# A change to a kernel

A Trainium2 kernel in raw Bass. Each change is traced through the code before it is run; then its result is given, and at the end why.

## The inputs

From the reference program:

~~~python
kernel_name = 'mk_gnn_resnorm_d2_gnn_r64_6af5fe'
~~~

The reference program's inputs, by name, type and shape:

~~~text
x: float32 [512, 128]
src: int32 [16896]
dst: int32 [16896]
edge_type_3: int32 [16896]
edge_weight: float32 [16896]
L0_gnn_conv1_wih: float32 [512, 128]
L0_gnn_conv1_whh: float32 [512, 128]
L0_gnn_conv1_bih: float32 [512]
L0_gnn_conv1_bhh: float32 [512]
L0_gnn_conv1_wl: float32 [128, 128]
L0_gnn_conv1_bl: float32 [128]
L0_gnn_conv1_wr: float32 [128, 128]
L0_gnn_conv2_wih: float32 [512, 128]
L0_gnn_conv2_whh: float32 [512, 128]
L0_gnn_conv2_bih: float32 [512]
L0_gnn_conv2_bhh: float32 [512]
L0_gnn_conv2_wl: float32 [128, 128]
L0_gnn_conv2_bl: float32 [128]
L0_gnn_conv2_wr: float32 [128, 128]
L1_gnn_weight: float32 [3, 128, 128]
~~~

## The kernel

This version passes the check below. Parts that the changes do not touch are left out, as marked.

~~~python
from contextlib import ExitStack
import numpy as np
import concourse.bass as bass
from concourse import mybir
F32 = mybir.dt.float32
F16 = mybir.dt.float16
I32 = mybir.dt.int32
ACT = mybir.ActivationFunctionType
ALU = mybir.AluOpType
P = 128
H_SCALE = 2.0 ** 8
W_SCALE = 2.0 ** 7
G_SCALE = H_SCALE * W_SCALE
EPS = 1e-5
LO = 32
WARM = 6
GATE_I, GATE_F, GATE_G, GATE_O = range(4)
BANKS = ((GATE_I, GATE_F), (GATE_G, GATE_O))
def build_program(nc, x, src, rel, turned_x, src_by_step, step_columns, src_cols, rel_cols, dst_cols, norm_cols,
                  turned_wih, turned_whh, turned_lin, bih, bhh, bl, rgcn_w, out):
    N, C = x.shape
    E = src.shape[0]
    T = E // N
    NR = rgcn_w.shape[0]
    K = N // P
    G = 4 * C
    HN = N // 2
    UN = 4
    IT = (T - 1) // UN
    SPAN = (T - 1) // 2
    DIRECT = (1, 1 + SPAN)
    DEEP = 5
    RUNS = (SPAN - 1) // DEEP
    SLOTS = DEEP * K
    fetched = [(l, t) for l in range(2) for t in range(1, T) if t not in DIRECT]
    TILES = E // P
    NPE, NG = 4, 8
    NM = NPE + NG
    GR = NM // 2
    BLOCKS = TILES // NM
    PT = BLOCKS * NPE
    GT = BLOCKS * NG
    AHEAD = 4
    NB = NR * K
    assert C == P and RUNS * DEEP == SPAN - 1 and TILES == PT + GT and N == G and NM == NB and NM <= SLOTS
    gate_table = [nc.dram_tensor(f"gate_table{l}", (N, 2 * G), F16, kind="Internal").ap() for l in range(2)]
    msg_table = nc.dram_tensor("msg_table", (N, NR * C), F32, kind="Internal").ap()
    msg_rows = msg_table.rearrange("n (r c) -> (n r) c", c=C)
    code_table = nc.dram_tensor("code_table", (PT, P), F16, kind="Internal").ap()
    with ExitStack() as ctx:
        early = ctx.enter_context(ExitStack())
        def sb_early(name, shape, dt):
            return early.enter_context(nc.sbuf_tensor(name, shape, dt))
        def sb(name, shape, dt):
            return ctx.enter_context(nc.sbuf_tensor(name, shape, dt))
        def sem(name):
            return ctx.enter_context(nc.semaphore(name))
        def pair(name):
            return [sem(f"{name}_{h}") for h in range(2)]
        gates = ctx.enter_context(nc.psum_tensor("gates", [P, 2, 2, 2 * HN], F32))
        work = ctx.enter_context(nc.psum_tensor("work", [P, 4, 512], F32))
        gate_bank = [gates[:, b // 2, b % 2, :] for b in range(4)]
        table_bank = [[gate_bank[2], gate_bank[3], work[:, 2, :], work[:, 3, :]],
                      [work[:, 0, :], work[:, 1, :], work[:, 3, :], gate_bank[2]]]
        sum_bank = [work[:, b, 0:HN] for b in (3, 2)]
        whhT = [sb_early(f"whhT{l}", [P, G], F32) for l in range(2)]
        lin_in = sb_early("lin_in", [P, 4, C], F32)
        src0_in = sb_early("src0_in", [P, N], I32)
        src_direct = sb_early("src_direct", [P, 2, N], I32)
        src_direct16 = sb_early("src_direct16", [P, 2, N], F16)
        bias_in = sb_early("bias_in", [1, 2, 2, G], F32)
        bias_sum = sb_early("bias_sum", [1, 2, G], F32)
        early.close()
        code_onehot = sb("code_onehot", [P, 2, NB, NPE * P], F16)
        msg_hi = sb("msg_hi", [P, AHEAD, GR, C], F16)
        x_nodes = sb("x_nodes", [P, K, C], F32)
        bias_parts = sb("bias_parts", [LO + 1, 2, G], F16)
        bl1_col = sb("bl1_col", [P, 1], F32)
        bl2_row = sb("bl2_row", [1, C], F32)
        rgcn_sb = sb("rgcn_sb", [P, NR, C], F32)
        src_steps = sb("src_steps", [P, T, K], I32)
        src_edges = sb("src_edges", [P, GT], I32)
        rel_edges = sb("rel_edges", [P, GT], I32)
        msg_index = sb("msg_index", [P, GT], I32)
        src_tiles = sb("src_tiles", [PT, P], I32)
        rel_tiles = sb("rel_tiles", [PT, P], I32)
        code_tiles = sb("code_tiles", [PT, P], F16)
        dst_edges = sb("dst_edges", [P, TILES], I32)
        norm_edges = sb("norm_edges", [P, TILES], F32)
        dst_f = sb("dst_f", [P, TILES], F32)
        ident = sb("ident", [P, P], F32)
        ident_scaled = sb("ident_scaled", [P, P], F16)
        ones_row = sb("ones_row", [1, P], F32)
        ones16 = sb("ones16", [LO + 1, P], F16)
        zeros16 = sb("zeros16", [P, 512], F16)
        node_iota_i = sb("node_iota_i", [P, N], I32)
        node_iota = sb("node_iota", [P, N], F16)
        block_iota_i = sb("block_iota_i", [P, NB], I32)
        block_iota = sb("block_iota", [P, NB], F32)
        xT = sb("xT", [P, N], F32)
        wihT = [sb(f"wihT{l}", [P, G], F32) for l in range(2)]
        whh_hi = [sb(f"whh_hi{l}", [P, G], F16) for l in range(2)]
        whh_lo = [sb(f"whh_lo{l}", [P, G], F16) for l in range(2)]
        linT = sb("linT", [P, 4, C], F32)
        src0_row = sb("src0_row", [P, N], F16)
        src_onehot = sb("src_onehot", [P, 3, K, N], F16)
        table_sb = sb("table_sb", [P, K, 2, G], F16)
# ... lines 108 to 115 left out
        h_full = sb("h_full", [P, 2, HN], F32)
        h_hi = sb("h_hi", [P, 2, HN], F16)
        h_lo = sb("h_lo", [P, 2, HN], F16)
        h1T = sb("h1T", [P, N], F32)
        y = sb("y", [P, K, C], F32)
        stats = sb("stats", [P, K, 6], F32)
        mean_var = sb("mean_var", [P, K, 2], F32)
        var_eps = sb("var_eps", [P, K], F32)
        std = sb("std", [P, K], F32)
        rstd = sb("rstd", [P, K], F32)
        x2 = sb("x2", [P, K, C], F32)
        x2T = sb("x2T", [P, N], F32)
        table2_sb = sb("table2_sb", [P, K, NR * C], F32)
        table2_hi = sb("table2_hi", [P, K, NR * C], F16)
        table2_lo = sb("table2_lo", [P, K, NR * C], F16)
        edge_rows = sb("edge_rows", [P, 2, NG, C], F32)
        msg_full = sb("msg_full", [P, 2, GR, C], F32)
        msg_lo = sb("msg_lo", [P, AHEAD, GR, C], F16)
# ... lines 134 to 136 left out
        result = sb("result", [P, K, C], F32)
        x_loaded = sem("x_loaded")
# ... lines 139 to 144 left out
        bl_loaded = sem("bl_loaded")
        rgcn_loaded = sem("rgcn_loaded")
        nodes_loaded = sem("nodes_loaded")
# ... lines 148 to 174 left out
        o_ready = pair("o_ready")
# ... lines 176 to 180 left out
        h_lo_ready = pair("h_lo_ready")
        sage_done = sem("sage_done")
        h1T_ready = sem("h1T_ready")
        ln = sem("ln")
        ln_std = sem("ln_std")
        x2_ready = sem("x2_ready")
        x2_turned = sem("x2_turned")
        x2T_ready = sem("x2T_ready")
        msg_projected = sem("msg_projected")
        msg_taken = sem("msg_taken")
        msg_stored = sem("msg_stored")
        table2_hi_ready = sem("table2_hi_ready")
        table2_lo_ready = sem("table2_lo_ready")
        edge_rows_in = [[sem(f"edge_rows_in{b}_{n}") for n in range(NG)] for b in range(2)]
# ... lines 195 to 202 left out
        agg_turned = sem("agg_turned")
        result_ready = sem("result_ready")
        result_stored = sem("result_stored")
        def tiles_of(c):
            by_pe, by_pool = [(True, n) for n in range(NPE)], [(False, n) for n in range(NG)]
            return by_pe + by_pool if c else by_pool + by_pe
        def edge_column(c, m):
            by_pe, n = tiles_of(c)[m]
            column = c * NPE + n if by_pe else PT + c * NG + n
            return slice(column, column + 1)
        def gathered(c, n):
            return gate_bank[2 * (c % 2) + n // 2][:, n % 2 * C:(n % 2 + 1) * C]
        def groups():
            return ((k, *divmod(k, 2)) for k in range(2 * BLOCKS))
        def steps_done(l, t):
            return l * T + t + 1
        def store_half(engine, h):
            engine.wait_ge(result_ready, 2 * (h + 1))
            engine.dma_start(out[h * HN:(h + 1) * HN, :].rearrange("(k p) c -> p k c", p=P),
                             result[:, 2 * h:2 * (h + 1), :]).then_inc(result_stored, 16)
        block = ctx.enter_context(nc.Block())
        @block.sync
        def _(sp):
            def store_chunk(l, k):
                sp.wait_ge(table_lo, l * K + k + 1)
                sp.dma_start(gate_table[l][k * P:(k + 1) * P, :],
                             table_sb[:, k, :, :].rearrange("p a g -> p (a g)")).then_inc(table_stored, 16)
            sp.dma_start(xT[:, :], turned_x).then_inc(x_loaded, 16)
            sp.dma_start(src0_in[:, :], src_by_step[0, :].partition_broadcast(P)).then_inc(src0_loaded, 16)
            sp.dma_start(bias_in[:, 0, 0, :], bih[0].rearrange("(a g) -> a g", a=1)).then_inc(bias_loaded[0], 16)
            sp.dma_start(src_steps[:, :, :], step_columns).then_inc(src_loaded, 16)
            sp.dma_start(whhT[0][:, :], turned_whh[0]).then_inc(whh_loaded[0], 16)
            sp.dma_start(lin_in[:, :, :], turned_lin).then_inc(lin_loaded, 16)
            for e, t in enumerate(DIRECT):
                sp.dma_start(src_direct[:, e, :], src_by_step[t, :].partition_broadcast(P)
                             ).then_inc(src_direct_loaded, 16)
            sp.dma_start(wihT[1][:, :], turned_wih[1]).then_inc(wih_loaded[1], 16)
            sp.dma_start(whhT[1][:, :], turned_whh[1]).then_inc(whh_loaded[1], 16)
            sp.dma_start(bias_in[:, 1, 0, :], bih[1].rearrange("(a g) -> a g", a=1)).then_inc(bias_loaded[1], 16)
            sp.dma_start(bias_in[:, 1, 1, :], bhh[1].rearrange("(a g) -> a g", a=1)).then_inc(bias_loaded[1], 16)
            sp.dma_start(bl1_col[:, :], bl[0].rearrange("(p a) -> p a", a=1)).then_inc(bl_loaded, 16)
            sp.dma_start(bl2_row[:, :], bl[1].rearrange("(a c) -> a c", a=1)).then_inc(bl_loaded, 16)
            for k in range(K):
                store_chunk(0, k)
            sp.dma_start(rgcn_sb[:, :, :], rgcn_w.rearrange("r i o -> i r o")).then_inc(rgcn_loaded, 16)
            sp.dma_start(x_nodes[:, :, :], x.rearrange("(k p) c -> p k c", p=P)).then_inc(nodes_loaded, 16)
            for buf, a in ((src_tiles, src), (rel_tiles, rel)):
                sp.dma_start(buf[:, :], a[0:PT * P].rearrange("(t p) -> t p", p=P)).then_inc(edges_loaded, 16)
            for buf, a in ((src_edges, src_cols[:, PT:]), (rel_edges, rel_cols[:, PT:]),
                           (dst_edges, dst_cols), (norm_edges, norm_cols)):
                sp.dma_start(buf[:, :], a).then_inc(edges_loaded, 16)
            sp.wait_ge(code_computed, 1)
            sp.dma_start(code_table, code_tiles[:, :]).then_inc(code_stored, 16)
            sp.wait_ge(code_stored, 16)
            for c in range(BLOCKS):
                sp.wait_ge(h_full_ready[0], T // 4 + 2 * c)
                sp.dma_start(code[:, c * NPE * P:(c + 1) * NPE * P],
                             code_table[c * NPE:(c + 1) * NPE, :].rearrange("t p -> (t p)").partition_broadcast(P)
                             ).then_inc(code_loaded, 16)
            for k in range(K):
                store_chunk(1, k)
            for k in range(K):
                sp.wait_ge(msg_taken, k + 1)
                sp.dma_start(msg_table[k * P:(k + 1) * P, :], table2_sb[:, k, :]).then_inc(msg_stored, 16)
            store_half(sp, 0)
            sp.wait_ge(result_stored, 32)
        @block.gpsimd
        def _(pool):
            pool.memset(ident[:, :], 0.0).then_inc(ident_ready, 1)
            pool.wait_ge(ident_ready, 1)
            pool.affine_select(out=ident[:, :], in_=ident[:, :], compare_op=ALU.not_equal, fill=1.0, base=0,
                               pattern=[[-1, P]], channel_multiplier=1).then_inc(ident_ready, 1)
            pool.iota(node_iota_i[:, :], pattern=[[1, N]], base=0, channel_multiplier=0).then_inc(iota_ready, 1)
            pool.iota(block_iota_i[:, :], pattern=[[P, NB]], base=0, channel_multiplier=1).then_inc(iota_ready, 1)
            pool.wait_ge(iota_ready, 2)
            pool.tensor_copy(block_iota[:, :], block_iota_i[:, :]).then_inc(iota_ready, 1)
            pool.wait_ge(src_loaded, 16)
            for turn, (l, t) in enumerate(fetched):
                j = turn % DEEP
                if turn == 0 or fetched[turn - 1][0] != l:
                    pool.wait_ge(table_stored, 16 * K * (l + 1))
                if turn >= DEEP:
                    pool.wait_ge(gates1[1], steps_done(*fetched[turn - DEEP]))
                for k in range(K):
                    pool.indirect_dma_start(
                        rows[:, j * K + k, :, :].rearrange("p a g -> p (a g)"), None, gate_table[l],
                        bass.IndirectOffsetOnAxis(src_steps[:, t, k:k + 1], axis=0)
                        ).then_inc(rows_in[j * K + k], 16)
            pool.wait_ge(edge_ready, 2)
            pool.wait_ge(msg_stored, 16 * K)
            for c in range(BLOCKS):
                if c >= 1:
                    pool.wait_ge(pe_gathered, c * NPE)
                for n in range(NG):
                    if c >= 2:
                        pool.wait_ge(msg_full_ready, (c - 2) * NM + tiles_of(c - 2).index((False, n)) + 1)
                    pool.indirect_dma_start(
                        edge_rows[:, c % 2, n, :], None, msg_rows,
                        bass.IndirectOffsetOnAxis(msg_index[:, c * NG + n:c * NG + n + 1], axis=0)
                        ).then_inc(edge_rows_in[c % 2][n], 16)
        @block.scalar
        def _(act):
# ... lines 305 to 307 left out
            def table_parts(l):
                if l == 1:
                    act.wait_ge(table_stored, 16 * K)
                for k in range(K):
                    act.wait_ge(projected, l * K + k + 1)
                    act.activation(table_sb[:, k, 0, :], table_bank[l][k], ACT.Copy).then_inc(table_hi, 1)
            table_parts(0)
            def tanh_of_cell(h, counted):
                act.wait_ge(c_ready[h], counted)
                act.activation(tanh_c[:, h, :], cell[:, h, :], ACT.Tanh).then_inc(tanh_ready[h], 1)
            def high_of_h(h, counted):
                act.wait_ge(h_full_ready[h], counted)
                act.activation(h_hi[:, h, :], h_full[:, h, :], ACT.Copy).then_inc(h_hi_ready[h], 1)
            def gates_i_f(h, counted, scale):
                act.wait_ge(gates0[h], counted)
                act.activation(act_if[:, h, :], gates[:, h, 0, :], ACT.Sigmoid, scale=scale).then_inc(if_ready[h], 1)
            def gate_g(h, counted, scale):
                act.wait_ge(gates1[h], counted)
                act.activation(act_g[:, h, :], gates[:, h, 1, 0:HN], ACT.Tanh, scale=scale).then_inc(g_ready[h], 1)
            def gate_o(h, scale):
                act.activation(act_o[:, h, :], gates[:, h, 1, HN:], ACT.Sigmoid, scale=scale).then_inc(o_ready[h], 1)
            for l in range(2):
                gates_i_f(0, l * T + 1, 1.0)
# ... lines 331 to 334 left out
                if l == 0:
                    act.wait_ge(lin_loaded, 16)
                    for a, scale in enumerate((1 / H_SCALE, 1.0) * 2):
                        act.activation(linT[:, a, :], lin_in[:, a, :], ACT.Copy, scale=scale).then_inc(lin_ready, 1)
                gates_i_f(1, l * T + 1, 1.0)
                gate_g(1, l * T + 1, 1.0)
# ... lines 341 to 354 left out
                        tanh_of_cell(1, now)
                def sage_relu(h):
                    act.wait_ge(sage_done, h + 1)
                    act.activation(h1T[:, h * HN:(h + 1) * HN], work[:, 2, h * HN:(h + 1) * HN], ACT.Relu,
                                   bias=bl1_col[:, :]).then_inc(h1T_ready, 1)
                if l == 0:
                    act.wait_ge(bl_loaded, 32)
                    sage_relu(0)
                    sage_relu(1)
                    table_parts(1)
            act.preload_act_table(ACT.Sqrt)
            def norm_std(which):
                act.wait_ge(ln, which * (2 * K + 4) + 2 * K + 3)
                act.activation(std[:, :], var_eps[:, :], ACT.Sqrt).then_inc(ln_std, 1)
            norm_std(0)
            for k in range(K):
                act.wait_ge(x2_turned, k + 1)
                act.activation(x2T[:, k * P:(k + 1) * P], work[:, k, 0:P], ACT.Copy).then_inc(x2T_ready, 1)
            for k in range(0, K, 2):
                act.wait_ge(msg_projected, k + 1)
                if k >= 2:
                    act.wait_ge(msg_taken, k)
                act.activation(table2_sb[:, k, :], gate_bank[k][:, 0:NR * C], ACT.Copy).then_inc(msg_taken, 1)
            for k in range(K):
                act.wait_ge(msg_taken, k + 1)
                act.activation(table2_hi[:, k, :], table2_sb[:, k, :], ACT.Copy).then_inc(table2_hi_ready, 1)
            for k, c, g in groups():
                if k >= 2:
                    act.wait_ge(msg_lo_ready, k - 1)
                for m in range(g * GR, (g + 1) * GR):
# ... lines 385 to 389 left out
                    act.activation(msg_full[:, k % 2, m - g * GR, :], gathered(c, n) if by_pe else edge_rows[:, c % 2, n, :],
                                   ACT.Copy, scale=norm_edges[:, edge_column(c, m)]).then_inc(msg_full_ready, 1)
                if k >= AHEAD:
                    act.wait_ge(msg_free, k - AHEAD + 1)
                act.wait_ge(msg_full_ready, (k + 1) * GR)
                act.activation(msg_hi[:, k % AHEAD, :, :], msg_full[:, k % 2, :, :], ACT.Copy).then_inc(msg_hi_ready, 1)
            act.wait_ge(msg_free, 2 * BLOCKS)
            for h in range(2):
# ... lines 398 to 402 left out
        def _(dve):
            def split_whh(l):
                dve.wait_ge(whh_loaded[l], 16)
                dve.tensor_scalar(whh_hi[l][:, :], whhT[l][:, :], W_SCALE, None,
                                  op0=ALU.mult).then_inc(whh_ready, 1)
                dve.wait_ge(whh_ready, 2 * l + 1)
                dve.scalar_tensor_tensor(whh_lo[l][:, :], whhT[l][:, :], W_SCALE, whh_hi[l][:, :],
                                         op0=ALU.mult, op1=ALU.subtract).then_inc(whh_ready, 1)
            def table_parts(l):
                for k in range(K):
                    dve.wait_ge(table_hi, l * K + k + 1)
                    dve.tensor_tensor(table_sb[:, k, 1, :], table_bank[l][k], table_sb[:, k, 0, :],
                                      ALU.subtract).then_inc(table_lo, 1)
            def split_bias(l):
                dve.wait_ge(bias_loaded[l], 32)
                dve.tensor_tensor(bias_sum[:, l, :], bias_in[:, l, 0, :], bias_in[:, l, 1, :],
                                  ALU.add).then_inc(bias_ready, 1)
                dve.wait_ge(bias_zeroed, 1)
                dve.wait_ge(bias_ready, 3 * l + 1)
                dve.tensor_copy(bias_parts[0:1, l, :], bias_sum[:, l, :]).then_inc(bias_ready, 1)
                dve.wait_ge(bias_ready, 3 * l + 2)
                dve.tensor_tensor(bias_parts[LO:LO + 1, l, :], bias_sum[:, l, :], bias_parts[0:1, l, :],
                                  ALU.subtract).then_inc(bias_ready, 1)
            dve.memset(zeros16[:, :], 0.0).then_inc(warm_ready, 1)
            dve.memset(ones16[:, :], 1.0)
            dve.memset(bias_parts[:, :, :], 0.0).then_inc(bias_zeroed, 1)
            dve.memset(ones_row[:, :], 1.0)
            split_bias(0)
            dve.wait_ge(src0_loaded, 16)
            dve.tensor_copy(src0_row[:, :], src0_in[:, :]).then_inc(src0_row_ready, 1)
            dve.wait_ge(iota_ready, 3)
            dve.wait_ge(src0_row_ready, 1)
            for b in range(K):
                dve.tensor_scalar(src_onehot[:, 0, b, :], src0_row[:, :], block_iota[:, b:b + 1], None,
                                  op0=ALU.is_equal).then_inc(src0_ready, 1)
            dve.wait_ge(ident_ready, 2)
            dve.tensor_scalar(ident_scaled[:, :], ident[:, :], G_SCALE, None, op0=ALU.mult).then_inc(ident16_ready, 1)
            table_parts(0)
            def direct_onehot(e):
                for b in range(K):
                    ins = dve.tensor_scalar(src_onehot[:, 1 + e, b, :], src_direct16[:, e, :], block_iota[:, b:b + 1],
                                            G_SCALE, op0=ALU.is_equal, op1=ALU.mult)
                ins.then_inc(direct_ready[e], 1)
# ... lines 446 to 449 left out
            def prepare_edges():
                dve.tensor_copy(node_iota[:, :], node_iota_i[:, :])
                dve.wait_ge(edges_loaded, 96)
                dve.scalar_tensor_tensor(code_tiles[:, :], rel_tiles[:, :], float(N), src_tiles[:, :],
                                         op0=ALU.mult, op1=ALU.add).then_inc(code_computed, 1)
                dve.tensor_copy(dst_f[:, :], dst_edges[:, :]).then_inc(edge_ready, 1)
                dve.scalar_tensor_tensor(msg_index[:, :], src_edges[:, :], float(NR), rel_edges[:, :],
                                         op0=ALU.mult, op1=ALU.add).then_inc(edge_ready, 1)
            def build_code(c, b):
                dve.tensor_scalar(code_onehot[:, c % 2, b, :], code[:, c * NPE * P:(c + 1) * NPE * P],
                                  block_iota[:, b:b + 1], None, op0=ALU.is_equal).then_inc(code_onehot_ready, 1)
            def new_h(h, counted):
                dve.wait_ge(tanh_ready[h], counted)
                dve.scalar_tensor_tensor(h_full[:, h, :], act_o[:, h, :], H_SCALE, tanh_c[:, h, :],
                                         op0=ALU.mult, op1=ALU.mult).then_inc(h_full_ready[h], 1)
            def low_of_h(h, counted):
                dve.wait_ge(h_hi_ready[h], counted)
                dve.tensor_tensor(h_lo[:, h, :], h_full[:, h, :], h_hi[:, h, :], ALU.subtract
                                  ).then_inc(h_lo_ready[h], 1)
            def first_cell(h):
                dve.wait_ge(g_ready[h], l * T + 1)
                dve.tensor_tensor(cell[:, h, :], act_if[:, h, 0:HN], act_g[:, h, :], ALU.mult).then_inc(c_ready[h], 1)
            def build_codes(blocks):
                if l == 1:
                    for b in blocks:
                        build_code(0, b)
            for l in range(2):
# ... lines 477 to 483 left out
                    split_whh(0)
                    split_bias(1)
                low_of_h(0, l * T + 1)
                build_codes(range(8, NB))
                first_cell(1)
                new_h(1, l * T + 1)
                if l == 0:
                    split_whh(1)
                    prepare_edges()
                    direct_onehot(1)
                def products(h):
                    dve.wait_ge(if_ready[h], now)
                    dve.tensor_tensor(prod_fc[:, h, :], act_if[:, h, HN:], cell[:, h, :], ALU.mult)
                    dve.wait_ge(g_ready[h], now)
                    dve.tensor_tensor(prod_ig[:, h, :], act_if[:, h, 0:HN], act_g[:, h, :], ALU.mult
                                      ).then_inc(ig_ready[h], 1)
                def new_cell(h):
                    dve.wait_ge(ig_ready[h], step)
                    dve.tensor_tensor(cell[:, h, :], prod_ig[:, h, :], prod_fc[:, h, :], ALU.add
                                      ).then_inc(c_ready[h], 1)
# ... lines 504 to 515 left out
                if l == 0:
                    table_parts(1)
            steps = [0]
            def link(ins):
                steps[0] += 1
                ins.then_inc(ln, 1)
            def layer_norm(which, summed, first, residual, dest, ready):
                for h in range(2):
                    chunks = (2 * h, 2 * h + 1)
                    dve.wait_ge(summed, first + h)
                    link(dve.tensor_tensor(y[:, 2 * h:2 * (h + 1), :], sum_bank[h].rearrange("p (k c) -> p k c", k=2),
                                           residual[:, 2 * h:2 * (h + 1), :], ALU.add))
                    dve.wait_ge(ln, steps[0])
                    for k in chunks:
                        link(dve.bn_stats(stats[:, k, :], y[:, k, :]))
                    for k in chunks:
                        dve.wait_ge(ln, steps[0] - 1)
                        link(dve.bn_aggr(mean_var[:, k, :], stats[:, k, :]))
                dve.wait_ge(ln, steps[0])
                link(dve.tensor_scalar(var_eps[:, :], mean_var[:, :, 1], EPS, None, op0=ALU.add))
                dve.wait_ge(ln_std, which + 1)
                link(dve.reciprocal(rstd[:, :], std[:, :]))
                dve.wait_ge(ln, steps[0])
                for k in range(K):
                    dve.tensor_scalar(dest[:, k, :], y[:, k, :], mean_var[:, k, 0:1], rstd[:, k:k + 1],
                                      op0=ALU.subtract, op1=ALU.mult).then_inc(ready, 1)
            dve.wait_ge(nodes_loaded, 16)
            layer_norm(0, sage_done, 3, x_nodes, x2, x2_ready)
            for k in range(1, K, 2):
                dve.wait_ge(msg_projected, k + 1)
                dve.wait_ge(msg_taken, k)
                dve.tensor_copy(table2_sb[:, k, :], gate_bank[k][:, 0:NR * C]).then_inc(msg_taken, 1)
            for k in range(K):
                dve.wait_ge(table2_hi_ready, k + 1)
                dve.tensor_tensor(table2_lo[:, k, :], table2_sb[:, k, :], table2_hi[:, k, :],
                                  ALU.subtract).then_inc(table2_lo_ready, 1)
            for b in range(NB):
                build_code(1, b)
            for k, c, g in groups():
                if k >= AHEAD:
                    dve.wait_ge(msg_free, k - AHEAD + 1)
                for m in range(g * GR, (g + 1) * GR):
                    dve.tensor_scalar(dst_onehot[c % 2 * NM + m], node_iota[:, :], dst_f[:, edge_column(c, m)], None,
                                      op0=ALU.is_equal).then_inc(onehot_ready, 1)
                    if c + 2 < BLOCKS:
                        if m == 0:
                            dve.wait_ge(pe_gathered, (c + 1) * NPE)
                        build_code(c + 2, m)
                dve.wait_ge(msg_hi_ready, k + 1)
                dve.tensor_tensor(msg_lo[:, k % AHEAD, :, :], msg_full[:, k % 2, :, :], msg_hi[:, k % AHEAD, :, :],
                                  ALU.subtract).then_inc(msg_lo_ready, 1)
            layer_norm(1, agg_turned, 1, x2, result, result_ready)
        @block.tensor
        def _(pe):
            def add_bias(l, k, first=False, last=False):
                return pe.matmul(table_bank[l][k], ones16[:, :], bias_parts[:, l, :], start=first, stop=last,
                                 skip_group_check=True)
            def project(l, inT, k, first=False, last=False):
                return pe.matmul(table_bank[l][k], inT[:, k * P:(k + 1) * P], wihT[l][:, :], start=first, stop=last,
                                 skip_group_check=True)
            def keep_warm(bank, n):
                for _ in range(n):
                    pe.matmul(bank, zeros16[:, 0:P], zeros16[:, :], start=True, stop=True)
            pe.wait_ge(warm_ready, 1)
            keep_warm(work[:, 0, :], WARM)
            def step0_gates(l, h, blocks):
                for k in blocks:
                    for b in range(2):
                        for q, gate in enumerate(BANKS[b]):
                            for part in range(2):
                                mm = pe.matmul(gates[:, h, b, q * HN:(q + 1) * HN],
                                               table_sb[:, k, part, gate * P:(gate + 1) * P],
                                               src_onehot[:, 0, k, h * HN:(h + 1) * HN],
                                               start=(k == 0 and q == 0 and part == 0),
                                               stop=(k == K - 1 and q == 1 and part == 1), skip_group_check=True)
                        if k == K - 1:
                            mm.then_inc((gates0, gates1)[b][h], 1)
            pe.wait_ge(x_loaded, 16)
            pe.wait_ge(wih_loaded[0], 16)
            for k in range(K):
                project(0, xT, k, first=True)
                pe.wait_ge(bias_ready, 3)
                add_bias(0, k, last=True).then_inc(projected, 1)
            pe.wait_ge(src0_ready, K)
            for k in range(K):
                pe.wait_ge(table_lo, k + 1)
                step0_gates(0, 0, (k,))
            step0_gates(0, 1, range(K))
            pe.wait_ge(ident16_ready, 1)
            pe.wait_ge(whh_ready, 2)
            pe.wait_ge(lin_ready, 4)
            pe.matmul(work[:, 2, :], linT[:, 1, :], xT[:, :], start=True, stop=False, skip_group_check=True)
            for l in range(2):
                hi, lo = whh_hi[l], whh_lo[l]
                def input_part(h, b):
                    for q, gate in enumerate(BANKS[b]):
                        for k in range(2):
                            for part in range(2):
                                mm = pe.matmul(gates[:, h, b, q * HN + k * P:q * HN + (k + 1) * P],
                                               rows[:, j * K + 2 * h + k, part, gate * P:(gate + 1) * P],
                                               ident_scaled[:, :], start=(q == 0 and k == 0 and part == 0),
                                               stop=False, skip_group_check=True)
                    return mm
                def products(h, b, weights, state, last=False):
                    for q, gate in enumerate(BANKS[b]):
                        for w in weights:
                            mm = pe.matmul(gates[:, h, b, q * HN:(q + 1) * HN], w[:, gate * P:(gate + 1) * P],
                                           state[:, h, :], start=False, stop=last and q == 1,
                                           skip_group_check=True)
                    return mm
                def recurrent(h, split):
                    pe.wait_ge(h_hi_ready[h], split)
                    products(h, 0, (hi, lo), h_hi)
                    pe.wait_ge(h_lo_ready[h], split)
                    products(h, 0, (hi,), h_lo, True).then_inc(gates0[h], 1)
                    products(h, 1, (hi, lo), h_hi)
                    products(h, 1, (hi,), h_lo, True).then_inc(gates1[h], 1)
                def direct_part(e, h, b):
                    for k in range(K):
                        for q, gate in enumerate(BANKS[b]):
                            for part in range(2):
                                pe.matmul(gates[:, h, b, q * HN:(q + 1) * HN],
                                          table_sb[:, k, part, gate * P:(gate + 1) * P],
                                          src_onehot[:, 1 + e, k, h * HN:(h + 1) * HN],
                                          start=(k == 0 and q == 0 and part == 0), stop=False, skip_group_check=True)
                for e, t in enumerate(DIRECT):
                    pe.wait_ge(direct_ready[e], 1)
                    for h in range(2):
                        pe.wait_ge(if_ready[h], l * T + t)
                        direct_part(e, h, 0)
                        pe.wait_ge(o_ready[h], l * T + t)
                        direct_part(e, h, 1)
                    for h in range(2):
                        recurrent(h, l * (T - h) + t)
                    with pe.Fori(0, RUNS) as i:
                        for j in range(DEEP):
                            before = i * DEEP + (l * T + t + j + 1)
                            for h in range(2):
# ... lines 654 to 656 left out
                                input_part(h, 0)
                                pe.wait_ge(o_ready[h], before)
                                input_part(h, 1)
                            for h in range(2):
                                recurrent(h, i * DEEP + (l * (T - h) + t + j + 1))
                def sage_node_major(h):
                    pe.wait_ge(h_full_ready[h], T * (l + 1))
                    for k in range(2):
                        mm = pe.matmul(sum_bank[h][:, k * P:(k + 1) * P], h_full[:, h, k * P:(k + 1) * P],
                                       linT[:, 2, :], start=False, stop=(k == 1), skip_group_check=True)
                    mm.then_inc(sage_done, 1)
                def sage_turned(h):
                    pe.wait_ge(h_full_ready[h], T * (l + 1))
                    pe.matmul(work[:, 2, h * HN:(h + 1) * HN], linT[:, 0, :], h_full[:, h, :], start=False, stop=True,
                              skip_group_check=True).then_inc(sage_done, 1)
                if l == 0:
                    pe.wait_ge(whh_ready, 4)
                    pe.wait_ge(bias_ready, 6)
# ... lines 675 to 678 left out
                    sage_turned(0)
                    pe.wait_ge(o_ready[1], T)
                    add_bias(1, K - 1, first=True)
                    pe.wait_ge(h1T_ready, 1)
                    project(1, h1T, 0, last=True).then_inc(projected, 1)
                    sage_turned(1)
                    project(1, h1T, 1, last=True).then_inc(projected, 1)
                    pe.wait_ge(h1T_ready, 2)
                    project(1, h1T, 2, last=True).then_inc(projected, 1)
                    project(1, h1T, 3, last=True).then_inc(projected, 1)
                    for k in range(K):
                        pe.wait_ge(table_lo, K + k + 1)
                        step0_gates(1, 0, (k,))
                    step0_gates(1, 1, range(K))
                    pe.wait_ge(bl_loaded, 32)
                    for k in range(K):
                        o = sum_bank[k // 2][:, k % 2 * P:(k % 2 + 1) * P]
                        pe.matmul(o, h1T[:, k * P:(k + 1) * P], linT[:, 3, :], start=(k % 2 == 0), stop=False,
                                  skip_group_check=True)
                        pe.matmul(o, ones_row[:, :], bl2_row[:, :], start=False, stop=False,
                                  skip_group_check=True)
                else:
                    keep_warm(work[:, 0, :], WARM)
                    sage_node_major(0)
                    keep_warm(work[:, 0, :], 2)
                    sage_node_major(1)
                    keep_warm(work[:, 0, :], 10)
            for k in range(K):
                pe.wait_ge(x2_ready, k + 1)
                pe.transpose(work[:, k, 0:P], x2[:, k, :], ident[:, :]).then_inc(x2_turned, 1)
            pe.wait_ge(rgcn_loaded, 16)
            for k in range(K):
                pe.wait_ge(x2T_ready, k + 1)
                pe.matmul(gate_bank[k][:, 0:NR * C], x2T[:, k * P:(k + 1) * P],
                          rgcn_sb[:, :, :].rearrange("p r c -> p (r c)"), start=True, stop=True).then_inc(msg_projected, 1)
            pe.matmul(work[:, 1, :], zeros16[:, 0:P], zeros16[:, :], start=True, stop=False, skip_group_check=True)
            keep_warm(work[:, 0, :], 2 * WARM)
            pe.wait_ge(table2_lo_ready, K)
            def gather(c):
                pe.wait_ge(code_onehot_ready, (c + 1) * NB)
                for n in range(NPE):
                    for b in range(NB):
                        r, k = divmod(b, K)
                        for part, table in enumerate((table2_hi, table2_lo)):
                            mm = pe.matmul(gathered(c, n), code_onehot[:, c % 2, b, n * P:(n + 1) * P],
                                           table[:, k, r * C:(r + 1) * C], start=(n % 2 == 0 and b == 0 and part == 0),
                                           stop=(n % 2 == 1 and b == NB - 1 and part == 1), skip_group_check=True)
                    mm.then_inc(pe_gathered, 1)
            def add_messages(k, slot, part):
                for m in range(GR):
                    mm = pe.matmul(work[:, 1, :], part[:, k % AHEAD, m, :], dst_onehot[slot + m], start=False, stop=False,
                                   skip_group_check=True)
                return mm
# ... lines 732 to 740 left out
            for h in range(2):
                pe.wait_ge(aggT_ready, h + 1)
                for k in range(2):
                    mm = pe.transpose(sum_bank[h][:, k * P:(k + 1) * P], aggT[:, h * HN + k * P:h * HN + (k + 1) * P],
                                      ident[:, :])
                mm.then_inc(agg_turned, 1)
_LSTM = ["wih", "whh", "bih", "bhh", "wl", "bl", "wr"]
_INS = (["x", "src", "dst", "edge_type_3", "edge_weight"]
# ... lines 749 to 762 left out
def kernel(**inputs):
# ... lines 764 to 767 left out
    for name in _INS:
        a = np.ascontiguousarray(inputs[name])
        arrays[f"in_{name}"] = a
        aps[name] = nc.dram_tensor(f"in_{name}", a.shape, mybir.dt.from_np(a.dtype), kind="ExternalInput").ap()
    out = nc.dram_tensor("out", inputs["x"].shape, F32, kind="ExternalOutput").ap()
    laid = lay_out(arrays)
    for name, a in laid.items():
        arrays[name] = a
        aps[name] = nc.dram_tensor(name, a.shape, mybir.dt.from_np(a.dtype), kind="ExternalInput").ap()
    both = {w: [aps[f"L0_gnn_conv{l}_{w}"] for l in (1, 2)] for w in ("bih", "bhh", "bl")}
# ... lines 778 to 784 left out
~~~

## The check

Each version is built for the chip and then run in the instruction-level simulator with its race detector on. The run must end, and the outputs must be finite and agree with the reference within bounds. A version can fail by a data race, a semaphore race, a deadlock, NaN or inf, wrong values, a read of memory that it has not written, or a refusal by the build. The simulator fills memory that was never written with NaN and refuses most reads of bytes that still belong to an earlier tile.

## Change 1, to the kernel above

~~~diff
--- before.py
+++ after.py
@@ -63,6 +63,7 @@
         table_bank = [[gate_bank[2], gate_bank[3], work[:, 2, :], work[:, 3, :]],
                       [work[:, 0, :], work[:, 1, :], work[:, 3, :], gate_bank[2]]]
         sum_bank = [work[:, b, 0:HN] for b in (3, 2)]
+        turned_bank = [work[:, b, 0:HN] for b in (1, 0)]
         whhT = [sb_early(f"whhT{l}", [P, G], F32) for l in range(2)]
         lin_in = sb_early("lin_in", [P, 4, C], F32)
         src0_in = sb_early("src0_in", [P, N], I32)
@@ -76,7 +77,8 @@
         x_nodes = sb("x_nodes", [P, K, C], F32)
         bias_parts = sb("bias_parts", [LO + 1, 2, G], F16)
         bl1_col = sb("bl1_col", [P, 1], F32)
-        bl2_row = sb("bl2_row", [1, C], F32)
+        bl2_col = sb("bl2_col", [P, 1], F32)
+        bl2_rows = sb("bl2_rows", [P, C], F32)
         rgcn_sb = sb("rgcn_sb", [P, NR, C], F32)
         src_steps = sb("src_steps", [P, T, K], I32)
         src_edges = sb("src_edges", [P, GT], I32)
@@ -90,7 +92,7 @@
         dst_f = sb("dst_f", [P, TILES], F32)
         ident = sb("ident", [P, P], F32)
         ident_scaled = sb("ident_scaled", [P, P], F16)
-        ones_row = sb("ones_row", [1, P], F32)
+        mean_of_rows = sb("mean_of_rows", [P, P], F32)
         ones16 = sb("ones16", [LO + 1, P], F16)
         zeros16 = sb("zeros16", [P, 512], F16)
         node_iota_i = sb("node_iota_i", [P, N], I32)
@@ -98,6 +100,8 @@
         block_iota_i = sb("block_iota_i", [P, NB], I32)
         block_iota = sb("block_iota", [P, NB], F32)
         xT = sb("xT", [P, N], F32)
+        xT_biased = sb("xT_biased", [P, N], F32)
+        rgcn_centred = sb("rgcn_centred", [P, NR * C], F32)
         wihT = [sb(f"wihT{l}", [P, G], F32) for l in range(2)]
         whh_hi = [sb(f"whh_hi{l}", [P, G], F16) for l in range(2)]
         whh_lo = [sb(f"whh_lo{l}", [P, G], F16) for l in range(2)]
@@ -124,7 +128,7 @@
         std = sb("std", [P, K], F32)
         rstd = sb("rstd", [P, K], F32)
         x2 = sb("x2", [P, K, C], F32)
-        x2T = sb("x2T", [P, N], F32)
+        yT = sb("yT", [P, N], F32)
         table2_sb = sb("table2_sb", [P, K, NR * C], F32)
         table2_hi = sb("table2_hi", [P, K, NR * C], F16)
         table2_lo = sb("table2_lo", [P, K, NR * C], F16)
@@ -184,8 +188,11 @@
         ln = sem("ln")
         ln_std = sem("ln_std")
         x2_ready = sem("x2_ready")
-        x2_turned = sem("x2_turned")
-        x2T_ready = sem("x2T_ready")
+        residual_ready = sem("residual_ready")
+        mean_ready = sem("mean_ready")
+        centred_ready = sem("centred_ready")
+        turned_sum_done = sem("turned_sum_done")
+        yT_ready = sem("yT_ready")
         msg_projected = sem("msg_projected")
         msg_taken = sem("msg_taken")
         msg_stored = sem("msg_stored")
@@ -233,6 +240,7 @@
             sp.dma_start(src_steps[:, :, :], step_columns).then_inc(src_loaded, 16)
             sp.dma_start(whhT[0][:, :], turned_whh[0]).then_inc(whh_loaded[0], 16)
             sp.dma_start(lin_in[:, :, :], turned_lin).then_inc(lin_loaded, 16)
+            sp.dma_start(rgcn_sb[:, :, :], rgcn_w.rearrange("r i o -> i r o")).then_inc(rgcn_loaded, 16)
             for e, t in enumerate(DIRECT):
                 sp.dma_start(src_direct[:, e, :], src_by_step[t, :].partition_broadcast(P)
                              ).then_inc(src_direct_loaded, 16)
@@ -241,10 +249,10 @@
             sp.dma_start(bias_in[:, 1, 0, :], bih[1].rearrange("(a g) -> a g", a=1)).then_inc(bias_loaded[1], 16)
             sp.dma_start(bias_in[:, 1, 1, :], bhh[1].rearrange("(a g) -> a g", a=1)).then_inc(bias_loaded[1], 16)
             sp.dma_start(bl1_col[:, :], bl[0].rearrange("(p a) -> p a", a=1)).then_inc(bl_loaded, 16)
-            sp.dma_start(bl2_row[:, :], bl[1].rearrange("(a c) -> a c", a=1)).then_inc(bl_loaded, 16)
+            sp.dma_start(bl2_col[:, :], bl[1].rearrange("(p a) -> p a", a=1)).then_inc(bl_loaded, 16)
+            sp.dma_start(bl2_rows[:, :], bl[1].partition_broadcast(P)).then_inc(bl_loaded, 16)
             for k in range(K):
                 store_chunk(0, k)
-            sp.dma_start(rgcn_sb[:, :, :], rgcn_w.rearrange("r i o -> i r o")).then_inc(rgcn_loaded, 16)
             sp.dma_start(x_nodes[:, :, :], x.rearrange("(k p) c -> p k c", p=P)).then_inc(nodes_loaded, 16)
             for buf, a in ((src_tiles, src), (rel_tiles, rel)):
                 sp.dma_start(buf[:, :], a[0:PT * P].rearrange("(t p) -> t p", p=P)).then_inc(edges_loaded, 16)
@@ -358,7 +366,7 @@
                     act.activation(h1T[:, h * HN:(h + 1) * HN], work[:, 2, h * HN:(h + 1) * HN], ACT.Relu,
                                    bias=bl1_col[:, :]).then_inc(h1T_ready, 1)
                 if l == 0:
-                    act.wait_ge(bl_loaded, 32)
+                    act.wait_ge(bl_loaded, 48)
                     sage_relu(0)
                     sage_relu(1)
                     table_parts(1)
@@ -366,15 +374,17 @@
             def norm_std(which):
                 act.wait_ge(ln, which * (2 * K + 4) + 2 * K + 3)
                 act.activation(std[:, :], var_eps[:, :], ACT.Sqrt).then_inc(ln_std, 1)
+            for h in range(2):
+                act.wait_ge(turned_sum_done, h + 1)
+                act.activation(yT[:, h * HN:(h + 1) * HN], turned_bank[h], ACT.Copy).then_inc(yT_ready, 1)
             norm_std(0)
-            for k in range(K):
-                act.wait_ge(x2_turned, k + 1)
-                act.activation(x2T[:, k * P:(k + 1) * P], work[:, k, 0:P], ACT.Copy).then_inc(x2T_ready, 1)
+            act.wait_ge(ln, 2 * K + 4)
             for k in range(0, K, 2):
                 act.wait_ge(msg_projected, k + 1)
                 if k >= 2:
                     act.wait_ge(msg_taken, k)
-                act.activation(table2_sb[:, k, :], gate_bank[k][:, 0:NR * C], ACT.Copy).then_inc(msg_taken, 1)
+                act.activation(table2_sb[:, k, :], gate_bank[k][:, 0:NR * C], ACT.Copy, scale=rstd[:, k:k + 1]
+                               ).then_inc(msg_taken, 1)
             for k in range(K):
                 act.wait_ge(msg_taken, k + 1)
                 act.activation(table2_hi[:, k, :], table2_sb[:, k, :], ACT.Copy).then_inc(table2_hi_ready, 1)
@@ -426,7 +436,7 @@
             dve.memset(zeros16[:, :], 0.0).then_inc(warm_ready, 1)
             dve.memset(ones16[:, :], 1.0)
             dve.memset(bias_parts[:, :, :], 0.0).then_inc(bias_zeroed, 1)
-            dve.memset(ones_row[:, :], 1.0)
+            dve.memset(mean_of_rows[:, :], 1.0 / P)
             split_bias(0)
             dve.wait_ge(src0_loaded, 16)
             dve.tensor_copy(src0_row[:, :], src0_in[:, :]).then_inc(src0_row_ready, 1)
@@ -458,6 +468,18 @@
             def build_code(c, b):
                 dve.tensor_scalar(code_onehot[:, c % 2, b, :], code[:, c * NPE * P:(c + 1) * NPE * P],
                                   block_iota[:, b:b + 1], None, op0=ALU.is_equal).then_inc(code_onehot_ready, 1)
+            def add_bias_to_residual():
+                dve.wait_ge(bl_loaded, 48)
+                dve.wait_ge(x_loaded, 16)
+                dve.wait_ge(nodes_loaded, 16)
+                dve.tensor_scalar(xT_biased[:, :], xT[:, :], bl2_col[:, :], None, op0=ALU.add).then_inc(residual_ready, 1)
+                for k in range(K):
+                    dve.tensor_tensor(x_nodes[:, k, :], x_nodes[:, k, :], bl2_rows[:, :], ALU.add
+                                      ).then_inc(residual_ready, 1)
+            def centre_weights():
+                dve.wait_ge(mean_ready, 1)
+                dve.tensor_tensor(rgcn_centred[:, :], rgcn_sb[:, :, :].rearrange("p r c -> p (r c)"),
+                                  work[:, 0, 0:NR * C], ALU.subtract).then_inc(centred_ready, 1)
             def new_h(h, counted):
                 dve.wait_ge(tanh_ready[h], counted)
                 dve.scalar_tensor_tensor(h_full[:, h, :], act_o[:, h, :], H_SCALE, tanh_c[:, h, :],
@@ -487,6 +509,9 @@
                 build_codes(range(8, NB))
                 first_cell(1)
                 new_h(1, l * T + 1)
+                if l == 0:
+                    add_bias_to_residual()
+                    centre_weights()
                 if l == 0:
                     split_whh(1)
                     prepare_edges()
@@ -519,7 +544,7 @@
             def link(ins):
                 steps[0] += 1
                 ins.then_inc(ln, 1)
-            def layer_norm(which, summed, first, residual, dest, ready):
+            def statistics(which, summed, first, residual):
                 for h in range(2):
                     chunks = (2 * h, 2 * h + 1)
                     dve.wait_ge(summed, first + h)
@@ -536,19 +561,22 @@
                 dve.wait_ge(ln_std, which + 1)
                 link(dve.reciprocal(rstd[:, :], std[:, :]))
                 dve.wait_ge(ln, steps[0])
+            def normalise(dest, ready):
                 for k in range(K):
                     dve.tensor_scalar(dest[:, k, :], y[:, k, :], mean_var[:, k, 0:1], rstd[:, k:k + 1],
                                       op0=ALU.subtract, op1=ALU.mult).then_inc(ready, 1)
-            dve.wait_ge(nodes_loaded, 16)
-            layer_norm(0, sage_done, 3, x_nodes, x2, x2_ready)
+            dve.wait_ge(residual_ready, K + 1)
+            statistics(0, sage_done, 3, x_nodes)
             for k in range(1, K, 2):
                 dve.wait_ge(msg_projected, k + 1)
                 dve.wait_ge(msg_taken, k)
-                dve.tensor_copy(table2_sb[:, k, :], gate_bank[k][:, 0:NR * C]).then_inc(msg_taken, 1)
+                dve.tensor_scalar(table2_sb[:, k, :], gate_bank[k][:, 0:NR * C], rstd[:, k:k + 1], None,
+                                  op0=ALU.mult).then_inc(msg_taken, 1)
             for k in range(K):
                 dve.wait_ge(table2_hi_ready, k + 1)
                 dve.tensor_tensor(table2_lo[:, k, :], table2_sb[:, k, :], table2_hi[:, k, :],
                                   ALU.subtract).then_inc(table2_lo_ready, 1)
+            normalise(x2, x2_ready)
             for b in range(NB):
                 build_code(1, b)
             for k, c, g in groups():
@@ -564,7 +592,9 @@
                 dve.wait_ge(msg_hi_ready, k + 1)
                 dve.tensor_tensor(msg_lo[:, k % AHEAD, :, :], msg_full[:, k % 2, :, :], msg_hi[:, k % AHEAD, :, :],
                                   ALU.subtract).then_inc(msg_lo_ready, 1)
-            layer_norm(1, agg_turned, 1, x2, result, result_ready)
+            dve.wait_ge(x2_ready, K)
+            statistics(1, agg_turned, 1, x2)
+            normalise(result, result_ready)
         @block.tensor
         def _(pe):
             def add_bias(l, k, first=False, last=False):
@@ -602,6 +632,9 @@
                 step0_gates(0, 0, (k,))
             step0_gates(0, 1, range(K))
             pe.wait_ge(ident16_ready, 1)
+            pe.wait_ge(rgcn_loaded, 16)
+            pe.matmul(work[:, 0, 0:NR * C], mean_of_rows[:, :], rgcn_sb[:, :, :].rearrange("p r c -> p (r c)"),
+                      start=True, stop=True).then_inc(mean_ready, 1)
             pe.wait_ge(whh_ready, 2)
             pe.wait_ge(lin_ready, 4)
             pe.matmul(work[:, 2, :], linT[:, 1, :], xT[:, :], start=True, stop=False, skip_group_check=True)
@@ -665,6 +698,8 @@
                         mm = pe.matmul(sum_bank[h][:, k * P:(k + 1) * P], h_full[:, h, k * P:(k + 1) * P],
                                        linT[:, 2, :], start=False, stop=(k == 1), skip_group_check=True)
                     mm.then_inc(sage_done, 1)
+                    pe.matmul(turned_bank[h], linT[:, 2, :], h_full[:, h, :], start=False, stop=True,
+                              skip_group_check=True).then_inc(turned_sum_done, 1)
                 def sage_turned(h):
                     pe.wait_ge(h_full_ready[h], T * (l + 1))
                     pe.matmul(work[:, 2, h * HN:(h + 1) * HN], linT[:, 0, :], h_full[:, h, :], start=False, stop=True,
@@ -690,27 +725,27 @@
                         pe.wait_ge(table_lo, K + k + 1)
                         step0_gates(1, 0, (k,))
                     step0_gates(1, 1, range(K))
-                    pe.wait_ge(bl_loaded, 32)
                     for k in range(K):
-                        o = sum_bank[k // 2][:, k % 2 * P:(k % 2 + 1) * P]
-                        pe.matmul(o, h1T[:, k * P:(k + 1) * P], linT[:, 3, :], start=(k % 2 == 0), stop=False,
+                        pe.matmul(sum_bank[k // 2][:, k % 2 * P:(k % 2 + 1) * P], h1T[:, k * P:(k + 1) * P], linT[:, 3, :],
+                                  start=(k % 2 == 0), stop=False, skip_group_check=True)
+                    pe.wait_ge(residual_ready, 1)
+                    for h in range(2):
+                        pe.matmul(turned_bank[h], linT[:, 3, :], h1T[:, h * HN:(h + 1) * HN], start=True, stop=False,
                                   skip_group_check=True)
-                        pe.matmul(o, ones_row[:, :], bl2_row[:, :], start=False, stop=False,
+                        pe.matmul(turned_bank[h], ident[:, :], xT_biased[:, h * HN:(h + 1) * HN], start=False, stop=False,
                                   skip_group_check=True)
                 else:
-                    keep_warm(work[:, 0, :], WARM)
+                    pe.wait_ge(o_ready[0], T * (l + 1))
+                    keep_warm(gate_bank[0], WARM - 3)
                     sage_node_major(0)
-                    keep_warm(work[:, 0, :], 2)
+                    keep_warm(gate_bank[0], 1)
                     sage_node_major(1)
-                    keep_warm(work[:, 0, :], 10)
+                    keep_warm(gate_bank[3], 2)
+            pe.wait_ge(centred_ready, 1)
             for k in range(K):
-                pe.wait_ge(x2_ready, k + 1)
-                pe.transpose(work[:, k, 0:P], x2[:, k, :], ident[:, :]).then_inc(x2_turned, 1)
-            pe.wait_ge(rgcn_loaded, 16)
-            for k in range(K):
-                pe.wait_ge(x2T_ready, k + 1)
-                pe.matmul(gate_bank[k][:, 0:NR * C], x2T[:, k * P:(k + 1) * P],
-                          rgcn_sb[:, :, :].rearrange("p r c -> p (r c)"), start=True, stop=True).then_inc(msg_projected, 1)
+                pe.wait_ge(yT_ready, k // 2 + 1)
+                pe.matmul(gate_bank[k][:, 0:NR * C], yT[:, k * P:(k + 1) * P], rgcn_centred[:, :], start=True, stop=True
+                          ).then_inc(msg_projected, 1)
             pe.matmul(work[:, 1, :], zeros16[:, 0:P], zeros16[:, :], start=True, stop=False, skip_group_check=True)
             keep_warm(work[:, 0, :], 2 * WARM)
             pe.wait_ge(table2_lo_ready, K)
~~~

### Trace

1. The diff, hunk by hunk.
   - `turned_bank` names work banks 1 and 0, 256 columns each.
   - `bl2_row` becomes `bl2_col` and `bl2_rows`; `ones_row` becomes `mean_of_rows`; `xT_biased` and `rgcn_centred` are new; `yT` replaces `x2T`.
   - Semaphores: `x2_turned` and `x2T_ready` go; `residual_ready`, `mean_ready`, `centred_ready`, `turned_sum_done` and `yT_ready` come.
   - SP: the `rgcn_sb` load moves up, and a third load counts on `bl_loaded`.
   - ACT: waits 48; copies `turned_bank` to `yT` before `norm_std(0)`; scales even table2 chunks by `rstd`.
   - DVE: memset of 1/P, `add_bias_to_residual`, `centre_weights`, `layer_norm` split in two, scaled odd chunks, `normalise(x2)` later.
   - PE: mean matmul into work bank 0, turned sums, no bl2 matmul, warm-up into gate banks, projection from `yT`.

2. Sizes. N = G = 4C = 512, K = 4, HN = 256, and NM = NB = 12 gives NR = 3, so NR*C = 384 fp32 fits one bank. SBUF growth is 2048 (`xT_biased`) + 1536 (`rgcn_centred`) plus a small column. The total cannot be formed with declarations left out.

3. Do moved or new buffers fall on the closed `early` range? The early tensors take 4096 + 2048 + 2048 + 4096 + 2048 + 8192 + 4096 = 26624 bytes. After the close, `code_onehot` takes 24576 and `msg_hi` 6144, ending at 30720. `x_nodes` and every new buffer start at or above 30720, so under stack allocation none aliases an early tensor.

4. Algebra. LayerNorm here has no affine part, so x2 @ W = rstd * (y @ W - mean(y) * colsum(W)) = rstd * y @ (W - colmean(W)). The matmul with `mean_of_rows` (1/128 everywhere) gives the column mean on every partition, and `centre_weights` subtracts it. `rstd[:, k:k + 1]` is per node, and the projection puts nodes on partitions. The values agree.

5. Turned sum. `turned_bank[h]` gets `linT[:, 3, :]`ᵀ @ h1T, then identityᵀ @ `xT_biased`, then `linT[:, 2, :]`ᵀ @ `h_full`. `linT` entry 2 carries 1/H_SCALE, cancelling the scale in `h_full`. Bias is per feature, hence `bl2_col` on partitions. In the node-major sum the removed `ones_row` matmul is replaced by `bl2_rows` added to `x_nodes`. Each bias enters once.

6. Accumulation bits. Does anything clear banks 1 or 0 between layer 0's end and the closing matmul? The Trainium skill's PSUM page says that a `start` matmul clears the bits of the whole bank. The two halves sit in different banks, each with its own `start=True`. Printed layer-1 PE work writes gate banks only, and the old `keep_warm(work[:, 0, :], ...)` calls now target `gate_bank`. The three left-out lines in the `Fori` body are not decided here. The partial sums survive the printed code.

7. Are banks 0 and 1 free when those starts run? They are `table_bank[1][1]`, bank 1, and `table_bank[1][0]`, bank 0. PE has waited `table_lo, K + k + 1` for k up to 3, so DVE has read them, and DVE itself waited for ACT's `table_hi`. Closed.

8. Mean matmul. Operands: `mean_of_rows` is memset before `split_bias(0)` on DVE's FIFO, and PE has waited `bias_ready` 3; `rgcn_loaded` is waited directly. Bank 0 earlier held only PE warm-up; `table_bank[0]` does not use it. DVE reads after `mean_ready` 1, with one PSUM input. The next printed PE user is layer 1's table; PE passes `direct_ready[1]` and `whh_ready` 4 first, both incremented by DVE instructions behind `centre_weights`. Closed.

9. Deadlock in the first trip? DVE waits `nodes_loaded` after `new_h(1, 1)`. SP reaches that load after four `store_chunk(0, k)`, needing `table_lo` 1..4, already given by `table_parts(0)`. `mean_ready` needs only `step0_gates`, `ident16_ready` and the early rgcn load. PE then waits `whh_ready` 2, from the earlier `split_whh(0)`. No cycle.

10. Counts. Three bl loads give 48; both printed waiters ask 48 and PE's old wait for 32 is gone. `residual_ready` reaches 1 + 4: PE asks 1 for `xT_biased`, DVE asks K + 1 = 5. The x_nodes updates use identical input and output ranges in place, one chunk per instruction.

11. `ln`: each half adds 1 + 2 + 2 = 5, so 10, then `var_eps` 11 and `rstd` 12. ACT waits 2K + 3 = 11 and 2K + 4 = 12; the second norm asks 12 + 11 = 23. The split kept the links. `statistics(0)` uses `sage_done` 3 and 4: layer 0 gave two and layer 1 gives two.

12. Warm-up into gate banks: can it hit an ACT read? `keep_warm(gate_bank[0], 3)` follows `o_ready[0]` at 2T. The ACT order of i/f, g, o for one half is partly left out; the printed layer start does i/f first, and ACT is FIFO. Bank 3 is h = 1, b = 1; its warm-up follows `h_full_ready[1]` at 2T, which needs `act_o[1]`. Gate banks 1 and 2 are likewise drained before projection.

13. `yT`: half h read by ACT after `turned_sum_done` h + 1. Projection k waits `yT_ready` k // 2 + 1: 1, 1, 2, 2, matching columns 0–255 and 256–511. `h_full` is not rewritten. PE restarts bank 1 and warms bank 0 only after `yT_ready` 2. While ACT reads bank 1, PE may write bank 0 and DVE may read banks 3 and 2: distinct banks.

14. Removed transposes also removed PE's wait on `x2_ready`. The old transposes overwrote banks 2 and 3, which needed it; now those banks are next written by the final transposes, behind the whole aggregation. `rgcn_centred` is guarded by `centred_ready` 1.

15. Table2: ACT k = 0, 2 and DVE k = 1, 3 alternate by `msg_taken`; DVE waits its own `rstd` through `ln`. A PSUM tensor with an SBUF pointer scalar is legal, and ACT Copy with a pointer scale already exists at `msg_full`. `y` and `mean_var` stay live until `normalise(x2)`, then `x2_ready` K is waited before `statistics(1)` overwrites them. ACT's reads of `rstd` precede messages and `agg_turned`.

16. Weighing: no fault was found. The riskiest new access is the mean matmul into bank 0 against layer 1's table, closed by `pe.wait_ge(direct_ready[e], 1)` at e = 1. Remaining doubt lies in left-out lines and SBUF room. The forecast is a pass.

Verdict before the run: it passes the check (chance of passing: 88 in 100).

### Result

The version passed the check.

## Why change 1 passed

A near version failed with a data race:

~~~text
PsumBankConflict: PSUM bank conflict (core 0): PE WRITE(work) and the earlier Activation READ(work) both use PSUM bank 5, partitions 0-31, and nothing orders them: the earlier instruction is Activation instruction #675 and engine PE is only synchronized with Activation instructions through #674.
Prior Instruction I-1512 : ACT Activation wait:S[turned_sum_done]>=1 out=[dt.float32@yT_set:[[512, 128], [1, 256]]] in=[dt.float32@work_set+512:[[2048, 128], [1, 256]], 0, 1, 0] func=ActivationFunctionType.Copy  update:S[yT_ready]++1
[cut]
~~~

From that version to this one (the hunks that bear on the fault; 4 others are left out):

~~~diff
--- before.py
+++ after.py
@@ -64,4 +64,5 @@
                       [work[:, 0, :], work[:, 1, :], work[:, 3, :], gate_bank[2]]]
         sum_bank = [work[:, b, 0:HN] for b in (3, 2)]
+        turned_bank = [work[:, b, 0:HN] for b in (1, 0)]
         whhT = [sb_early(f"whhT{l}", [P, G], F32) for l in range(2)]
         lin_in = sb_early("lin_in", [P, 4, C], F32)
@@ -376,5 +377,5 @@
             for h in range(2):
                 act.wait_ge(turned_sum_done, h + 1)
-                act.activation(yT[:, h * HN:(h + 1) * HN], work[:, 1, h * HN:(h + 1) * HN], ACT.Copy).then_inc(yT_ready, 1)
+                act.activation(yT[:, h * HN:(h + 1) * HN], turned_bank[h], ACT.Copy).then_inc(yT_ready, 1)
             norm_std(0)
             act.wait_ge(ln, 2 * K + 4)
@@ -696,5 +699,5 @@
                                        linT[:, 2, :], start=False, stop=(k == 1), skip_group_check=True)
                     mm.then_inc(sage_done, 1)
-                    pe.matmul(work[:, 1, h * HN:(h + 1) * HN], linT[:, 2, :], h_full[:, h, :], start=False, stop=(h == 1),
+                    pe.matmul(turned_bank[h], linT[:, 2, :], h_full[:, h, :], start=False, stop=True,
                               skip_group_check=True).then_inc(turned_sum_done, 1)
                 def sage_turned(h):
@@ -726,16 +729,17 @@
                         pe.matmul(sum_bank[k // 2][:, k % 2 * P:(k % 2 + 1) * P], h1T[:, k * P:(k + 1) * P], linT[:, 3, :],
                                   start=(k % 2 == 0), stop=False, skip_group_check=True)
-                    pe.matmul(work[:, 1, :], linT[:, 3, :], h1T[:, :], start=True, stop=False, skip_group_check=True)
                     pe.wait_ge(residual_ready, 1)
-                    pe.matmul(work[:, 1, :], ident[:, :], xT_biased[:, :], start=False, stop=False, skip_group_check=True)
-                    pe.wait_ge(rgcn_loaded, 16)
-                    pe.matmul(work[:, 0, 0:NR * C], mean_of_rows[:, :], rgcn_sb[:, :, :].rearrange("p r c -> p (r c)"),
-                              start=True, stop=True).then_inc(mean_ready, 1)
+                    for h in range(2):
+                        pe.matmul(turned_bank[h], linT[:, 3, :], h1T[:, h * HN:(h + 1) * HN], start=True, stop=False,
+                                  skip_group_check=True)
+                        pe.matmul(turned_bank[h], ident[:, :], xT_biased[:, h * HN:(h + 1) * HN], start=False, stop=False,
+                                  skip_group_check=True)
                 else:
-                    keep_warm(work[:, 0, :], WARM)
+                    pe.wait_ge(o_ready[0], T * (l + 1))
+                    keep_warm(gate_bank[0], WARM - 3)
                     sage_node_major(0)
-                    keep_warm(work[:, 0, :], 2)
+                    keep_warm(gate_bank[0], 1)
                     sage_node_major(1)
-                    keep_warm(work[:, 0, :], 10)
+                    keep_warm(gate_bank[3], 2)
             pe.wait_ge(centred_ready, 1)
             for k in range(K):
~~~

The easiest place to break is the end of layer 1. ACT copies half 0 of the turned sum to `yT` after `turned_sum_done` 1, while PE goes on to half 1 without waiting for ACT.

The near version kept both halves in `work[:, 1, :]`. Its message names an Activation READ of `work_set+512`, 256 columns, waiting `turned_sum_done>=1`, against a PE WRITE in PSUM bank 5. Four banks of `gates` plus work bank 1 give 5. The PE instruction is not named; it is likely the h = 1 matmul into columns 256 to 511. Different columns do not help: the message and the Trainium skill's PSUM page both apply the rule per bank and partitions.

Here `turned_bank = [work[:, b, 0:HN] for b in (1, 0)]` puts half 1 in work bank 0. PE returns to bank 1 only after the projection's wait, `yT_ready` 2 at k = 2.

Bank 0 now holds a live sum, so the `start=True` warm-ups had to leave it: they go to `gate_bank[0]` behind `pe.wait_ge(o_ready[0], T * (l + 1))` and to `gate_bank[3]`. The mean matmul likewise left that point. By the skill's PSUM page, `start` clears the bank's bits and overwrites what it writes, which would lose half 1.

On a chip. No chip run of this version is shown, and a pass in the simulator leaves that open.

The trace in hindsight. The forecast was right. Step 13 decided it, with step 6 on the accumulation bits: half 0 and half 1 use distinct banks, and bank 1 is reused only after `yT_ready` 2.

Step 6 is false in "Printed layer-1 PE work writes gate banks only": `sage_node_major` also writes work banks 3 and 2 through `sum_bank`, and banks 1 and 0 through `turned_bank`. All use `start=False`, so the conclusion stands.

Step 14 is true but incomplete in "The old transposes overwrote banks 2 and 3": they wrote `work[:, k, 0:P]` for k = 0 to 3, so banks 0 and 1 as well, and they also read `x2`.

Step 16 ranks the mean matmul riskiest; the near run broke at the turned sum's bank. Steps 6 and 12 lean partly on left-out lines. The pass settles, for the simulator, the doubts about left-out lines and SBUF room.

To carry over. When a PSUM sum is handed over in halves, with one half read while PE writes the next, check that the halves lie in different banks, and that no warm-up or other `start=True` matmul uses a bank whose sum is still live.
